# A change to a kernel

A Trainium2 kernel in Tile for eight cores. Each change is traced through the code before it is run; then its result is given, and at the end why.

## The inputs

From the reference program:

~~~python
kernel_name = 'mk_seq_preln_d1_jaxref_r4_0068f0'
~~~

The reference program's inputs, by name, type and shape, before any split over the cores:

~~~text
L0_attn_x_in: bfloat16 [4, 2048, 256]
L0_attn_W_in: bfloat16 [256, 512]
L0_attn_W_x: bfloat16 [256, 288]
L0_attn_W_dt: bfloat16 [256, 256]
L0_attn_b_dt: bfloat16 [256]
L0_attn_A_log: bfloat16 [256, 16]
L0_attn_D_param: bfloat16 [256]
L0_attn_W_out: bfloat16 [256, 256]
L0_attn_ln_g: bfloat16 [256]
L0_attn_ln_b: bfloat16 [256]
L0_ffn_W_r: bfloat16 [256, 256]
L0_ffn_W_k: bfloat16 [256, 256]
L0_ffn_W_v: bfloat16 [256, 256]
L0_ffn_mu_r: bfloat16 [256]
L0_ffn_mu_k: bfloat16 [256]
~~~

## The kernel

This version passes the check below. Lines that stand in the diff are not repeated here, as marked.

~~~python
from contextlib import ExitStack
import numpy as np
from concourse import bass, mybir
from concourse.libnrt import (
    PhysicalAddress,
    get_dma_mask_from_physical,
    logical_to_physical_core_id,
)
F32 = mybir.dt.float32
BF = mybir.dt.bfloat16
AF = mybir.ActivationFunctionType
OP = mybir.AluOpType
B, L, D, N = 4, 2048, 256, 16
EPS = 1e-5
CH = [256, 512, 512, 512, 256]
NCH = len(CH)
ST = [sum(CH[:k]) for k in range(NCH)]
TM = max(CH)
HM = TM // 2
def input_shard_spec():
    return {
        "L0_attn_x_in": (("core_a", "core_b"), None, None),
        "L0_attn_W_dt": (None, "hbm"),
        "L0_attn_b_dt": ("hbm",),
        "L0_attn_A_log": ("hbm", None),
        "L0_attn_D_param": ("hbm",),
    }
def _routes(arm):
    rank = arm.logical % 8
    first = arm.logical - rank
    out = {}
    for r in range(8):
        ph = logical_to_physical_core_id(first + r, arm.node_id_4 & 1, trn_type="TRN2")
        out[r] = (PhysicalAddress.from_phys(ph), get_dma_mask_from_physical(arm.pa.phys, ph))
    return rank, out
def _pick(mask, n):
    m, k = 0, 0
    for e in range(16):
        if mask >> e & 1 and k < n:
            m |= 1 << e
            k += 1
    return m
def kernel(tc, ins, outs):
    nc = tc.nc
    x = ins["L0_attn_x_in"][0]
    W_in, W_x, W_dt = ins["L0_attn_W_in"], ins["L0_attn_W_x"], ins["L0_attn_W_dt"]
    out = outs[0]
    ident_np = np.eye(128, dtype=np.float32)
    mask_np = (np.arange(128)[:, None] % 32 == np.arange(32)[None, :]).astype(np.float32)
    mask_np = np.repeat(mask_np, N, axis=1)
    consts = nc.inline_tensor(np.concatenate([ident_np, mask_np], 1).astype(mybir.dt.np(BF)), name="c_ident")
# ... lines 52 to 61 stand in the diff
        PST = es.enter_context(tc.psum_pool(name="pst", bufs=2))
        DR = es.enter_context(tc.tile_pool(name="dr", bufs=2, space=bass.MemoryType.DRAM))
        mm = nc.tensor.matmul
        V_, S_, G_ = nc.vector, nc.scalar, nc.gpsimd
        xt = P1.tile([128, L // 128, D], BF, name="xt")
        def load_x(a, b):
            nc.sync.dma_start(out=xt[:, a // 128:b // 128, :], in_=x[a:b, :].rearrange("(t p) d -> p t d", p=128))
        wx_n = P1.tile([128, 2, 288], BF, name="wx_n")
        win_n = P1.tile([128, 2, 256], BF, name="win_n")
        wdt = P1.tile([128, 2, 128], BF, name="wdt")
        wxo = P1.tile([128, 2, 128], BF, name="wxo")
        wzo = P1.tile([128, 2, 128], BF, name="wzo")
        bdt = P1.tile([128, 1], BF, name="bdt")
        alog = P1.tile([128, N], BF, name="alog")
# ... lines 76 to 91 stand in the diff
        mu = P1.tile([128, 2, 2], BF, name="mu")
        gb = P1.tile([128, 2, 256], BF, name="gb")
        gcol = P1.tile([128, 2], BF, name="gcol")
        xo = P1.tile([128, L // 256, D], BF, name="xo")
        wout_n = P1.tile([128, 2, 256], BF, name="wout_n")
        for nm in ("W_r", "W_k", "W_v"):
            wn[nm] = P1.tile([128, 2, 256], BF, name=f"n_{nm}")
        def late_loads():
            nc.sync.dma_start(out=wout_n[:], in_=ins["L0_attn_W_out"][:, :].rearrange("(c p) e -> p c e", p=128))
            nc.sync.dma_start(out=gb[:, 0, :], in_=ins["L0_attn_ln_g"][:].partition_broadcast(128))
            nc.sync.dma_start(out=gb[:, 1, :], in_=ins["L0_attn_ln_b"][:].partition_broadcast(128))
            nc.sync.dma_start(out=gcol[:], in_=ins["L0_attn_ln_g"][:].rearrange("(c p) -> p c", p=128))
            for nm in ("W_k", "W_r", "W_v"):
                nc.sync.dma_start(out=wn[nm][:], in_=ins["L0_ffn_" + nm][:, :].rearrange("(c p) e -> p c e", p=128))
            nc.sync.dma_start(out=mu[:, 0, :], in_=ins["L0_ffn_mu_r"][:].rearrange("(c p) -> p c", p=128))
            nc.sync.dma_start(out=mu[:, 1, :], in_=ins["L0_ffn_mu_k"][:].rearrange("(c p) -> p c", p=128))
            load_x(ST[2], L)
            for k in range(NCH):
                h = CH[k] // 2
                nc.sync.dma_start(out=xo[:, ST[k] // 256:(ST[k] + CH[k]) // 256, :], in_=x[bass.ds(dd * h + ST[k], h), :].rearrange("(t p) d -> p t d", p=128))
        hT = P1.tile([128, 2, L], BF, name="hT")
        yg = P1.tile([128, L], BF, name="yg")
        dl = P1.tile([128, L], F32, name="dl")
        uTz = []
        for i in range(2):
            t = P1.tile([128, 4, TM // 128, 128], BF, name=f"uTz{i}")
            V_.memset(t[:], 0.0)
            uTz.append(t)
        G = [P1.tile([128, 2, CH[k] // 2], BF, name=f"G{k}") for k in range(NCH)]
        HA = [P1.tile([128, 2], BF, name=f"HA{k}") for k in range(NCH)]
        G_.memset(HA[0][:], 0.0)
        OUTT = nc.dram_tensor("OUTT", [4 * L + 4 * TM, D], BF)
        OUT = [OUTT[4 * ST[k]:4 * (ST[k] + CH[k]), :].rearrange("(r t p) d -> r t p d", r=8, p=128) for k in range(NCH)]
        mh = P1.tile([128, TM // 128], F32, name="mh")
        V_.memset(mh[:], -0.5)
        def rstd(dst, var, nt, name):
            ve = P2.tile([128, TM // 128], F32, name="ve_" + name, tag="ve")
            V_.tensor_scalar(ve[:, 0:nt], var, EPS, None, op0=OP.add)
            G_.tensor_tensor(out=dst, in0=ve[:, 0:nt], in1=mh[:, 0:nt], op=OP.pow)
        def tp4(src, name):
            ps = PSH.tile([128, 2, 256], BF, name="ps_" + name, tag="h")
            for cc in range(2):
                for rc in range(2):
                    nc.tensor.transpose(ps[:, cc, rc * 128:(rc + 1) * 128], src[:, rc, cc * 128:(cc + 1) * 128], ident)
            return ps
        wxT = P1.tile([128, 2, 256], BF, name="wxT")
        winT = P1.tile([128, 2, 256], BF, name="winT")
        V = P1.tile([128, 2, 160], BF, name="V")
        Fw = P1.tile([128, 2, 160], BF, name="Fw")
# ... lines 141 to 203 stand in the diff
            nc.sync.dma_start(out=OUTT[4 * L:4 * L + 4 * TM, :].rearrange("(p q) d -> p q d", p=128), in_=zer[:, None, :].to_broadcast([128, nz, 256]))
            yield
        hd = {k: {} for k in range(NCH)}
        def headA(k):
            T = CH[k]
            nt, l0 = T // 128, ST[k]
# ... lines 210 to 253 stand in the diff
            nc.sync.dma_start(out=cdr[:, 0:T], in_=csb[:, 0:T])
            Cb = []
            for q in range(4):
                cq = PC.tile([128, 4, TM], BF, name=f"Cb{k}_{q}", tag="Cb")
# ... lines 258 to 285 stand in the diff
                if j % 2:
# ... lines 287 to 335 stand in the diff
                rank, rt = _routes(arm)
                for r in (rank, rank ^ 1):
                    pa, mk = rt[r]
                    off = ST[k] + (r % 2) * h
                    cc.remote_dma(G[k][:, rank % 2, :], yg[:, off:off + h], remote_sem=sem, pid=pa.pnc, routing_id=pa.rid, dma_engine_mask=mk)
            cc.wait_inc(sem, 32, acquire=[G[k][:]])
        def halo_exchange(cc, k, hl, sems):
            for arm in tc.SwitchCoreId([mybir.EngineType.Pool], n=256):
                rank, rt = _routes(arm)
                to = k + rank % 2
                if to < NCH:
                    pa, mk = rt[rank ^ 1]
                    cc.remote_dma(HA[to][:], hl[:], remote_sem=sems[to], pid=pa.pnc, routing_id=pa.rid, dma_engine_mask=mk)
                if rank % 2 or k:
                    cc.wait_inc(sems[k], 16, acquire=[HA[k][:]])
        def gather(cc, k, o, sem):
            for arm in tc.SwitchCoreId([mybir.EngineType.Pool], n=256):
                rank, rt = _routes(arm)
                pa, mk = rt[0]
                m = _pick(mk, 8)
                cc.remote_dma(OUT[k][rank].rearrange("t p d -> p t d"), o, remote_sem=sem, pid=pa.pnc, routing_id=pa.rid, dma_engine_mask=m)
                if rank == 0:
                    cc.wait_inc(sem, 64, acquire=[OUT[k]])
        def store(k):
            a, n = 4 * ST[k], 4 * CH[k]
# ... lines 361 to 377 stand in the diff
            mv2 = P2.tile([128, NM, 2], F32, name=f"tm2{k}", tag="tm2")
            rs2 = P2.tile([128, NM], F32, name=f"tr2{k}", tag="tr2")
            nm2 = P2.tile([128, NM], F32, name=f"tn2{k}", tag="tn2")
# ... lines 381 to 419 stand in the diff
                for c in range(2):
# ... lines 421 to 486 stand in the diff
~~~

## The check

Each version is built for the chip and then run in the instruction-level simulator with its race detector on. The run must end, and the outputs must be finite and agree with the reference within bounds. A version can fail by a data race, a semaphore race, a deadlock, NaN or inf, wrong values, a read of memory that it has not written, or a refusal by the build. The simulator fills memory that was never written with NaN and refuses most reads of bytes that still belong to an earlier tile. Tile gives a tile its slot at its first write; tiles of one tag take their slots in the order in which the code first writes them, while other ready work may be reordered; a deadlock over slots is found when the kernel is built.

## Change 1, to the kernel above

~~~diff
--- before.py
+++ after.py
@@ -52,10 +52,11 @@
     pid = nc.sync.partition_id()
     dd = pid % 2
     with ExitStack() as es:
+        es.enter_context(tc.manual_schedule())
         P1 = es.enter_context(tc.sbuf_pool(name="p1", bufs=1))
         P2 = es.enter_context(tc.sbuf_pool(name="p2", bufs=2))
-        P3 = es.enter_context(tc.sbuf_pool(name="p3", bufs=3))
-        PC = es.enter_context(tc.sbuf_pool(name="pc", bufs=6))
+        P3 = es.enter_context(tc.sbuf_pool(name="p3", bufs=4))
+        PC = es.enter_context(tc.sbuf_pool(name="pc", bufs=8))
         PSB = es.enter_context(tc.psum_pool(name="psb", bufs=2))
         PSY = es.enter_context(tc.psum_pool(name="psy", bufs=2))
         PSH = es.enter_context(tc.psum_pool(name="psh", bufs=2))
@@ -76,16 +77,16 @@
         cst = P1.tile([128, 128 + 32 * N], BF, name="cst")
         dbc = P1.tile([128, 128], BF, name="dbc")
         nc.scalar.dma_start(out=wx_n[:], in_=W_x[:, :].rearrange("(c p) e -> p c e", p=128))
+        nc.gpsimd.dma_start(out=cst[:], in_=consts[:, :])
         load_x(0, CH[0])
-        nc.gpsimd.dma_start(out=cst[:], in_=consts[:, :])
         nc.sync.dma_start(out=win_n[:], in_=W_in[:, 0:256].rearrange("(c p) e -> p c e", p=128))
         nc.sync.dma_start(out=wdt[:], in_=W_dt[:, :].rearrange("(c p) e -> p c e", p=128))
+        nc.sync.dma_start(out=bdt[:], in_=ins["L0_attn_b_dt"][:].rearrange("(p o) -> p o", o=1))
         nc.sync.dma_start(out=wxo[:], in_=W_in[:, bass.ds(dd * 128, 128)].rearrange("(c p) e -> p c e", p=128))
         nc.sync.dma_start(out=alog[:], in_=ins["L0_attn_A_log"][:, :])
-        nc.sync.dma_start(out=bdt[:], in_=ins["L0_attn_b_dt"][:].rearrange("(p o) -> p o", o=1))
+        nc.sync.dma_start(out=dbc[:], in_=ins["L0_attn_D_param"][:].partition_broadcast(128))
+        load_x(CH[0], ST[2])
         nc.sync.dma_start(out=wzo[:], in_=W_in[:, bass.ds(dd * 128 + 256, 128)].rearrange("(c p) e -> p c e", p=128))
-        load_x(CH[0], ST[2])
-        nc.sync.dma_start(out=dbc[:], in_=ins["L0_attn_D_param"][:].partition_broadcast(128))
         ident = cst[:, 0:128]
         mask = cst[:, 128:128 + 32 * N].rearrange("p (l n) -> p l n", n=N)
         wn = {}
@@ -141,63 +142,45 @@
         wxD = P1.tile([128, 2, 128], BF, name="wxD")
         Aneg = P1.tile([128, N], F32, name="Aneg")
         bdtf = P1.tile([128, 1], F32, name="bdtf")
-        def prep():
-            V_.tensor_copy(out=wxT[:], in_=tp4(wx_n, "wxT")[:])
-            S_.copy(out=winT[:], in_=tp4(win_n, "winT")[:])
-            vps = PSH.tile([128, 2, 128], F32, name="vps", tag="h")
-            for mc in range(2):
-                for kc in range(2):
-                    mm(vps[:, mc, :], lhsT=wxT[:, kc, mc * 128:(mc + 1) * 128], rhs=wdt[:, kc, :], start=kc == 0, stop=kc == 1)
-            V_.tensor_copy(out=V[:, :, 0:128], in_=vps[:])
-            G_.tensor_copy(out=V[:, :, 128:160], in_=wx_n[:, :, 256:288])
-            fps = PSH.tile([128, 2, 160], F32, name="fps", tag="h")
-            for mc in range(2):
-                for kc in range(2):
-                    mm(fps[:, mc, :], lhsT=winT[:, kc, mc * 128:(mc + 1) * 128], rhs=V[:, kc, :], start=kc == 0, stop=kc == 1)
-            V_.tensor_copy(out=Fw[:], in_=fps[:])
-            G_.tensor_copy(out=bdtf[:], in_=bdt[:])
-            S_.activation(out=Aneg[:], in_=alog[:], func=AF.Exp)
-            G_.tensor_scalar(Aneg[:], Aneg[:], -1.0, None, op0=OP.mult)
-            G_.tensor_tensor(out=wxD[:], in0=wxo[:], in1=dbc[:, None, :].to_broadcast([128, 2, 128]), op=OP.mult)
-        Wt = {}
+        muf = P1.tile([128, 2, 2], F32, name="muf")
+        mo = P1.tile([128, 2, 2], F32, name="mo")
+        gcf = P1.tile([128, 2], F32, name="gcf")
+        wst = P1.tile([128, 2, 6], F32, name="wst")
+        wmv = P1.tile([128, 2, 2], F32, name="wmv")
+        wo = P1.tile([128, 2, 256], BF, name="wo")
+        wog = P1.tile([128, 2, 256], BF, name="wog")
+        Dg = P1.tile([128, 2, 128], BF, name="Dg")
+        RA = P1.tile([128, 2, 256], BF, name="RA")
+        RB = P1.tile([128, 2, 256], BF, name="RB")
+        KA = P1.tile([128, 2, 256], BF, name="KA")
+        KB = P1.tile([128, 2, 256], BF, name="KB")
+        WV = P1.tile([128, 2, 256], BF, name="WV")
         def tail_prep():
-            late_loads()
-            yield
-            muf = P1.tile([128, 2, 2], F32, name="muf")
             G_.tensor_copy(out=muf[:], in_=mu[:])
-            mo = P1.tile([128, 2, 2], F32, name="mo")
             G_.tensor_scalar(mo[:], muf[:], -1.0, 1.0, op0=OP.mult, op1=OP.add)
-            gcf = P1.tile([128, 2], F32, name="gcf")
             G_.tensor_copy(out=gcf[:], in_=gcol[:])
             yield
-            wst = P1.tile([128, 2, 6], F32, name="wst")
-            wmv = P1.tile([128, 2, 2], F32, name="wmv")
             for c in range(2):
                 V_.bn_stats(out=wst[:, c, :], in_=wout_n[:, c, :])
                 V_.bn_aggr(out=wmv[:, c, :], in_=wst[:, c, :])
-            wo = P1.tile([128, 2, 256], BF, name="wo")
+                yield
             for c in range(2):
                 V_.tensor_scalar(wo[:, c, :], wout_n[:, c, :], wmv[:, c, 0:1], 0.5, op0=OP.subtract, op1=OP.mult)
-            wog = P1.tile([128, 2, 256], BF, name="wog")
-            G_.tensor_tensor(out=wog[:], in0=wo[:], in1=gb[:, 0:1, :].to_broadcast([128, 2, 256]), op=OP.mult)
-            Dg = P1.tile([128, 2, 128], BF, name="Dg")
+            yield
             for c in range(2):
+                G_.tensor_tensor(out=wog[:, c, :], in0=wo[:, c, :], in1=gb[:, 0, :], op=OP.mult)
                 G_.tensor_scalar(Dg[:, c, :], ident, gcf[:, c:c + 1], None, op0=OP.mult)
-            Wt.update(o=wo, og=wog, Dg=Dg)
-            yield
-            for i, nm in enumerate(("W_r", "W_k")):
+                yield
+            for i, (nm, a, b) in enumerate((("W_r", RA, RB), ("W_k", KA, KB))):
                 ps = tp4(wn[nm], nm)
-                a = P1.tile([128, 2, 256], BF, name=f"A_{nm}")
-                b = P1.tile([128, 2, 256], BF, name=f"B_{nm}")
+                yield
                 for kc in range(2):
                     V_.tensor_scalar(a[:, kc, :], ps[:, kc, :], muf[:, i, kc:kc + 1], None, op0=OP.mult)
                     S_.activation(out=b[:, kc, :], in_=ps[:, kc, :], func=AF.Copy, scale=mo[:, i, kc:kc + 1])
-                Wt[nm] = (a, b)
-                yield
+                    yield
             ps = tp4(wn["W_v"], "W_v")
-            v = P1.tile([128, 2, 256], BF, name="T_v")
-            V_.tensor_scalar(v[:], ps[:], 0.5, None, op0=OP.mult)
-            Wt["v"] = v
+            yield
+            V_.tensor_scalar(WV[:], ps[:], 0.5, None, op0=OP.mult)
             zer = P1.tile([128, 256], BF, name="zer")
             G_.memset(zer[:], 0.0)
             nz = 4 * TM // 128
@@ -210,44 +193,53 @@
             t0 = l0 // 128
             st = P2.tile([128, TM // 128, 6], F32, name=f"st{k}", tag="st")
             mv = P2.tile([128, TM // 128, 2], F32, name=f"mv{k}", tag="mv")
+            rs = P2.tile([128, TM // 128], F32, name=f"rs{k}", tag="rs")
+            nm = P2.tile([128, TM // 128], F32, name=f"nm{k}", tag="nm")
             for t in range(nt):
                 V_.bn_stats(out=st[:, t, :], in_=xt[:, t0 + t, :])
                 V_.bn_aggr(out=mv[:, t, :], in_=st[:, t, :])
-                yield
-            rs = P2.tile([128, TM // 128], F32, name=f"rs{k}", tag="rs")
+                if t % 2:
+                    yield
             rstd(rs[:, 0:nt], mv[:, 0:nt, 1], nt, f"a{k}")
-            nm = P2.tile([128, TM // 128], F32, name=f"nm{k}", tag="nm")
+            yield
             V_.scalar_tensor_tensor(nm[:, 0:nt], mv[:, 0:nt, 0], -1.0, rs[:, 0:nt], op0=OP.mult, op1=OP.mult)
             yield
             h = P2.tile([128, TM // 128, D], BF, name=f"h{k}", tag="h")
             tps = PSH.tile([128, 2, TM], BF, name=f"tps{k}", tag="h")
             for t in range(nt):
                 S_.activation(out=h[:, t, :], in_=xt[:, t0 + t, :], func=AF.Identity, scale=rs[:, t:t + 1], bias=nm[:, t:t + 1])
-                for c in range(2):
-                    nc.tensor.transpose(tps[:, c, t * 128:(t + 1) * 128], h[:, t, c * 128:(c + 1) * 128], ident)
-                yield
+                if t % 2:
+                    yield
+                if t % 2:
+                    for t2 in (t - 1, t):
+                        for c in range(2):
+                            nc.tensor.transpose(tps[:, c, t2 * 128:(t2 + 1) * 128], h[:, t2, c * 128:(c + 1) * 128], ident)
+            yield
             S_.copy(out=hT[:, 0, l0:l0 + T], in_=tps[:, 0, 0:T])
             V_.tensor_copy(out=hT[:, 1, l0:l0 + T], in_=tps[:, 1, 0:T])
-            ho = P2.tile([128, 2, HM], BF, name=f"ho{k}", tag="ho", bufs=3)
-            nc.sync.dma_start(out=ho[:, :, 0:T // 2], in_=hT[:, :, bass.ds(dd * (T // 2) + l0, T // 2)])
-            hd[k]["ho"] = ho
             yield
         def proj(ps, w, sl):
             for c in range(2):
                 mm(ps, lhsT=w(c), rhs=hT[:, c, sl], start=c == 0, stop=c == 1)
         def delta(ks):
-            for k in ks:
-                T, l0 = CH[k], ST[k]
-                sl = slice(l0, l0 + T)
-                dps = PSH.tile([128, TM], F32, name=f"dps{k}", tag="h")
-                proj(dps[:, 0:T], lambda c: Fw[:, c, 0:128], sl)
-                S_.activation(out=dl[:, sl], in_=dps[:, 0:T], func=AF.Softplus, bias=bdtf[:])
+            prev = None
+            for k in list(ks) + [None]:
+                if k is not None:
+                    T, l0 = CH[k], ST[k]
+                    dps = PSH.tile([128, TM], F32, name=f"dps{k}", tag="h")
+                    proj(dps[:, 0:T], lambda c: Fw[:, c, 0:128], slice(l0, l0 + T))
+                if prev is not None:
+                    p, ps = prev
+                    S_.activation(out=dl[:, ST[p]:ST[p] + CH[p]], in_=ps[:, 0:CH[p]], func=AF.Softplus, bias=bdtf[:])
+                prev = (k, dps)
+                if k is not None:
+                    yield
             yield
         def cpath(k):
             T, l0 = CH[k], ST[k]
-            sl = slice(l0, l0 + T)
             cps = PSH.tile([16, TM], F32, name=f"cps{k}", tag="h")
-            proj(cps[:, 0:T], lambda c: Fw[:, c, 144:160], sl)
+            proj(cps[:, 0:T], lambda c: Fw[:, c, 144:160], slice(l0, l0 + T))
+            yield
             csb = P2.tile([16, TM], BF, name=f"csb{k}", tag="csb")
             S_.copy(out=csb[:, 0:T], in_=cps[:, 0:T])
             cdr = DR.tile([16, TM], BF, name=f"cdr{k}", tag="cdr")
@@ -258,28 +250,39 @@
                 nc.sync.dma_start(out=cq[:, :, 0:T], in_=cdr[q * 4:(q + 1) * 4, 0:T].partition_broadcast(128))
                 Cb.append(cq)
             hd[k]["Cb"] = Cb
-            yield
-        def headB(k):
+            ho = P2.tile([128, 2, HM], BF, name=f"ho{k}", tag="ho", bufs=3)
+            nc.sync.dma_start(out=ho[:, :, 0:T // 2], in_=hT[:, :, bass.ds(dd * (T // 2) + l0, T // 2)])
+            hd[k]["ho"] = ho
+            yield
+        def bpath(k):
+            T = CH[k]
+            nt, l0 = T // 128, ST[k]
+            bps = PSH.tile([128, TM // 128, N], F32, name=f"bps{k}", tag="h")
+            for t in range(nt):
+                for c in range(2):
+                    mm(bps[:, t, :], lhsT=hT[:, c, l0 + t * 128:l0 + (t + 1) * 128], rhs=Fw[:, c, 128:144], start=c == 0, stop=c == 1)
+            yield
+            bsb = P2.tile([128, TM // 128, N], BF, name=f"bsb{k}", tag="bsb")
+            S_.copy(out=bsb[:, 0:nt], in_=bps[:, 0:nt])
+            yield
+            Dm = P2.tile([128, TM // 128, 32, N], BF, name=f"Dm{k}", tag="Dm")
+            V_.tensor_tensor(out=Dm[:, 0:nt], in0=mask[:, None].to_broadcast([128, nt, 32, N]), in1=bsb[:, 0:nt, None, :].to_broadcast([128, nt, 32, N]), op=OP.mult)
+            hd[k].update(Dm=Dm)
+            yield
+        def upath(k):
             T = CH[k]
             nt, l0 = T // 128, ST[k]
             sl = slice(l0, l0 + T)
-            bps = PSH.tile([128, TM // 128, N], F32, name=f"bps{k}", tag="h")
-            for t in range(nt):
-                for c in range(2):
-                    mm(bps[:, t, :], lhsT=hT[:, c, l0 + t * 128:l0 + (t + 1) * 128], rhs=Fw[:, c, 128:144], start=c == 0, stop=c == 1)
-            bsb = P2.tile([128, TM // 128, N], BF, name=f"bsb{k}", tag="bsb")
-            S_.copy(out=bsb[:, 0:nt], in_=bps[:, 0:nt])
-            Dm = P2.tile([128, TM // 128, 32, N], BF, name=f"Dm{k}", tag="Dm")
-            V_.tensor_tensor(out=Dm[:, 0:nt], in0=mask[:, None].to_broadcast([128, nt, 32, N]), in1=bsb[:, 0:nt, None, :].to_broadcast([128, nt, 32, N]), op=OP.mult)
-            yield
             xps = PSH.tile([128, TM], F32, name=f"xps{k}", tag="h")
             proj(xps[:, 0:T], lambda c: wxo[:, c, :], sl)
+            yield
             u = P2.tile([128, TM], BF, name=f"u{k}", tag="u")
             V_.tensor_tensor(out=u[:, 0:T], in0=dl[:, sl], in1=xps[:, 0:T], op=OP.mult)
             yield
             ups = PSH.tile([128, TM // 128, 128], BF, name=f"ups{k}", tag="h")
             for t in range(nt):
                 nc.tensor.transpose(ups[:, t, :], u[:, t * 128:(t + 1) * 128], ident)
+            yield
             uz = uTz[k % 2]
             for j in range(4):
                 r = slice(32 * j, 32 * j + 32)
@@ -287,49 +290,67 @@
                     S_.copy(out=uz[r, j, 0:nt], in_=ups[r, 0:nt])
                 else:
                     V_.tensor_copy(out=uz[r, j, 0:nt], in_=ups[r, 0:nt])
-            hd[k].update(Dm=Dm, uz=uz)
+                if j == 1:
+                    yield
+            hd[k].update(uz=uz)
             yield
         def zpath(k):
             T, l0 = CH[k], ST[k]
-            sl = slice(l0, l0 + T)
             zps = PSH.tile([128, TM], F32, name=f"zps{k}", tag="h")
-            proj(zps[:, 0:T], lambda c: wzo[:, c, :], sl)
+            proj(zps[:, 0:T], lambda c: wzo[:, c, :], slice(l0, l0 + T))
+            yield
             zt = P2.tile([128, TM], BF, name=f"zt{k}", tag="zt")
             S_.activation(out=zt[:, 0:T], in_=zps[:, 0:T], func=AF.Tanh, scale=0.5)
+            yield
             sz = P2.tile([128, TM], BF, name=f"sz{k}", tag="sz")
             V_.scalar_tensor_tensor(sz[:, 0:T], zt[:, 0:T], 1.0, zps[:, 0:T], op0=OP.add, op1=OP.mult)
             hd[k]["sz"] = sz
             yield
-        hprev = {}
-        def scan(k):
-            T = CH[k]
-            nt, l0 = T // 128, ST[k]
-            sl = slice(l0, l0 + T)
+        STEPS = [(k, n) for k in range(NCH) for n in range(N)]
+        dAs, bps_, hss, hcs, yps_ = {}, {}, {}, {}, {}
+        def s_exp(s):
+            k, n = STEPS[s]
+            T, l0 = CH[k], ST[k]
+            dA = P3.tile([128, TM], F32, name=f"dA{k}_{n}", tag="dA")
+            S_.activation(out=dA[:, 0:T], in_=dl[:, l0:l0 + T], func=AF.Exp, scale=Aneg[:, n:n + 1])
+            dAs[s] = dA
+        def s_b(s):
+            k, n = STEPS[s]
             H = hd[k]
-            yps = PSY.tile([128, TM], F32, name=f"yps{k}", tag="y")
-            for c in range(2):
-                mm(yps[:, 0:T], lhsT=wxD[:, c, :], rhs=hT[:, c, sl], start=c == 0, stop=False)
-            for n in range(N):
-                dA = P3.tile([128, TM], F32, name=f"dA{k}_{n}", tag="dA")
-                S_.activation(out=dA[:, 0:T], in_=dl[:, sl], func=AF.Exp, scale=Aneg[:, n:n + 1])
-                bp = PSB.tile([128, TM], F32, name=f"bp{k}_{n}", tag="b")
-                for t in range(nt):
-                    for j in range(4):
-                        o = t * 128 + j * 32
-                        mm(bp[:, o:o + 32], lhsT=H["uz"][:, j, t, :], rhs=H["Dm"][:, t, :, n], start=True, stop=True)
-                if n % 2 == 0:
-                    hs = P2.tile([128, 2, TM], BF, name=f"hs{k}_{n}", tag=f"hs{n // 2}")
-                init = 0.0 if k == 0 else hprev[n]
-                V_.tensor_tensor_scan(hs[:, n % 2, 0:T], dA[:, 0:T], bp[:, 0:T], init, op0=OP.mult, op1=OP.add)
-                hprev[n] = hs[:, n % 2, T - 1:T]
-                if n % 2 == 1:
-                    hc = P3.tile([128, 2, TM], BF, name=f"hc{k}_{n}", tag="hc")
-                    G_.tensor_tensor(out=hc[:, :, 0:T], in0=hs[:, :, 0:T], in1=H["Cb"][n // 4][:, n % 4 - 1:n % 4 + 1, 0:T], op=OP.mult)
-                    for i in range(2):
-                        mm(yps[:, 0:T], lhsT=ident, rhs=hc[:, i, 0:T], start=False, stop=(n == N - 1 and i == 1))
-                yield
-            V_.tensor_tensor(out=yg[:, sl], in0=yps[:, 0:T], in1=H["sz"][:, 0:T], op=OP.mult)
-            yield
+            bp = PSB.tile([128, TM], F32, name=f"bp{k}_{n}", tag="b")
+            for t in range(CH[k] // 128):
+                for j in range(4):
+                    o = t * 128 + j * 32
+                    mm(bp[:, o:o + 32], lhsT=H["uz"][:, j, t, :], rhs=H["Dm"][:, t, :, n], start=True, stop=True)
+            bps_[s] = bp
+        def s_scan(s):
+            k, n = STEPS[s]
+            T = CH[k]
+            if n % 2 == 0:
+                hss[s // 2] = P2.tile([128, 2, TM], BF, name=f"hs{k}_{n}", tag=f"hs{n // 2}")
+            hs = hss[s // 2]
+            init = 0.0 if k == 0 else hss[(s - N) // 2][:, n % 2, CH[k - 1] - 1:CH[k - 1]]
+            V_.tensor_tensor_scan(hs[:, n % 2, 0:T], dAs.pop(s)[:, 0:T], bps_.pop(s)[:, 0:T], init, op0=OP.mult, op1=OP.add)
+        def s_cmul(p):
+            k, n = STEPS[2 * p]
+            T = CH[k]
+            hc = P3.tile([128, 2, TM], BF, name=f"hc{k}_{n}", tag="hc", bufs=3)
+            G_.tensor_tensor(out=hc[:, :, 0:T], in0=hss[p][:, :, 0:T], in1=hd[k]["Cb"][n // 4][:, n % 4:n % 4 + 2, 0:T], op=OP.mult)
+            hcs[p] = hc
+        def s_yacc(p):
+            k, n = STEPS[2 * p]
+            T = CH[k]
+            if n == 0:
+                yps = PSY.tile([128, TM], F32, name=f"yps{k}", tag="y")
+                for c in range(2):
+                    mm(yps[:, 0:T], lhsT=wxD[:, c, :], rhs=hT[:, c, ST[k]:ST[k] + T], start=c == 0, stop=False)
+                yps_[k] = yps
+            hc = hcs.pop(p)
+            for i in range(2):
+                mm(yps_[k][:, 0:T], lhsT=ident, rhs=hc[:, i, 0:T], start=False, stop=(n == N - 2 and i == 1))
+        def s_yg(k):
+            T = CH[k]
+            V_.tensor_tensor(out=yg[:, ST[k]:ST[k] + T], in0=yps_.pop(k)[:, 0:T], in1=hd[k]["sz"][:, 0:T], op=OP.mult)
         def pair_exchange(cc, k, sem):
             h = CH[k] // 2
             for arm in tc.SwitchCoreId([mybir.EngineType.Pool], n=256):
@@ -361,17 +382,12 @@
             off = ((pid + 7) // 8) * (4 * L - a) + a
             nc.sync.dma_start(out=out[:, ST[k]:ST[k] + CH[k], :], in_=OUTT[bass.ds(off, n), :].rearrange("(b q) d -> b q d", b=B))
         def tail(cc, k):
-            H = hd[k]
             HT = CH[k] // 2
             nt = HT // 128
             NM = HM // 128
-            ho = H["ho"]
-            wo, wog, Dg, (RA, RB), (KA, KB), WV = Wt["o"], Wt["og"], Wt["Dg"], Wt["W_r"], Wt["W_k"], Wt["v"]
+            ho = hd[k]["ho"]
+            Gk = G[k]
             xb = P2.tile([128, NM, D], F32, name=f"xb{k}", tag="xb")
-            x0 = ST[k] // 256
-            G_.tensor_tensor(out=xb[:, 0:nt], in0=xo[:, x0:x0 + nt, :], in1=gb[:, 1:2, :].to_broadcast([128, nt, 256]), op=OP.add)
-            yield
-            Gk = G[k]
             var = P2.tile([128, NM], F32, name=f"va{k}", tag="va")
             rs = P2.tile([128, NM], F32, name=f"tr{k}", tag="tr")
             st2 = P2.tile([128, NM, 6], F32, name=f"ts2{k}", tag="ts2")
@@ -381,39 +397,53 @@
             x1 = P2.tile([128, NM, D], F32, name=f"x1{k}", tag="x1")
             sq = P2.tile([128, D], BF, name=f"sq{k}", tag="sq")
             h2 = P2.tile([128, NM, D], BF, name=f"h2{k}", tag="h2")
+            hl = P2.tile([128, 2], BF, name=f"hl{k}", tag="hl")
+            h2T = P2.tile([128, 2, HM + 1], BF, name=f"h2T{k}", tag="h2T")
+            kr = P2.tile([128, 2, HM], BF, name=f"kr{k}", tag="kr")
+            kq = P2.tile([128, 2, HM], BF, name=f"kq{k}", tag="kq")
+            tr = P2.tile([128, NM, D], F32, name=f"trr{k}", tag="trr")
+            of = P2.tile([128, NM, D], F32, name=f"of{k}", tag="of")
+            o = P2.tile([128, NM, D], BF, name=f"o{k}", tag="o")
+            x0 = ST[k] // 256
+            G_.tensor_tensor(out=xb[:, 0:nt], in0=xo[:, x0:x0 + nt, :], in1=gb[:, 1:2, :].to_broadcast([128, nt, 256]), op=OP.add)
             rv = PST.tile([128, NM, D], F32, name=f"rv{k}", tag="t")
             rg = PST.tile([128, NM, D], F32, name=f"rg{k}", tag="t")
-            for t in range(nt):
-                cs = slice(t * 128, (t + 1) * 128)
-                for ps, w, dg in ((rv, wo, None), (rg, wog, Dg)):
+            for ps, w, dg in ((rv, wo, None), (rg, wog, Dg)):
+                for t in range(nt):
+                    cs = slice(t * 128, (t + 1) * 128)
                     for e in range(2):
                         mm(ps[:, t, :], lhsT=Gk[:, e, cs], rhs=w[:, e, :], start=e == 0, stop=False)
                     for c in range(2):
                         mm(ps[:, t, c * 128:(c + 1) * 128], lhsT=ho[:, c, cs], rhs=ident if dg is None else dg[:, c, :], start=False, stop=c == 1)
+            yield
+            for t in range(nt):
                 S_.activation(out=sq[:], in_=rv[:, t, :], func=AF.Square, scale=1.0 / 16.0, accum_out=var[:, t:t + 1])
             yield
             rstd(rs[:, 0:nt], var[:, 0:nt], nt, f"b{k}")
+            yield
             for t in range(nt):
                 V_.scalar_tensor_tensor(x1[:, t, :], rg[:, t, :], rs[:, t:t + 1], xb[:, t, :], op0=OP.mult, op1=OP.add)
                 V_.bn_stats(out=st2[:, t, :], in_=x1[:, t, :])
                 V_.bn_aggr(out=mv2[:, t, :], in_=st2[:, t, :])
+                if t == nt - 1:
+                    rstd(rs2[:, 0:nt], mv2[:, 0:nt, 1], nt, f"c{k}")
                 yield
-            rstd(rs2[:, 0:nt], mv2[:, 0:nt, 1], nt, f"c{k}")
             V_.scalar_tensor_tensor(nm2[:, 0:nt], mv2[:, 0:nt, 0], -1.0, rs2[:, 0:nt], op0=OP.mult, op1=OP.mult)
+            for t in range(nt):
+                S_.activation(out=h2[:, t, :], in_=x1[:, t, :], func=AF.Identity, scale=rs2[:, t:t + 1], bias=nm2[:, t:t + 1])
+            yield
             hps = PST.tile([128, 2, HM], BF, name=f"hps{k}", tag="t")
             for t in range(nt):
-                S_.activation(out=h2[:, t, :], in_=x1[:, t, :], func=AF.Identity, scale=rs2[:, t:t + 1], bias=nm2[:, t:t + 1])
                 for c in range(2):
                     nc.tensor.transpose(hps[:, c, t * 128:(t + 1) * 128], h2[:, t, c * 128:(c + 1) * 128], ident)
             yield
-            hl = P2.tile([128, 2], BF, name=f"hl{k}", tag="hl")
             S_.copy(out=hl[:], in_=hps[:, :, HT - 1])
-            h2T = P2.tile([128, 2, HM + 1], BF, name=f"h2T{k}", tag="h2T")
             S_.copy(out=h2T[:, :, 1:HT + 1], in_=hps[:, :, 0:HT])
             halo_exchange(cc, k, hl, cc.sems[2 * NCH:])
+            yield
+            yield
             G_.tensor_copy(out=h2T[:, :, 0], in_=HA[k][:])
-            for _ in range(4):
-                yield
+            yield
             kps = PST.tile([128, 2, HM], F32, name=f"kps{k}", tag="t")
             for m in range(2):
                 ms = slice(m * 128, (m + 1) * 128)
@@ -421,66 +451,130 @@
                     mm(kps[:, m, 0:HT], lhsT=KA[:, c, ms], rhs=h2T[:, c, 1:HT + 1], start=c == 0, stop=False)
                 for c in range(2):
                     mm(kps[:, m, 0:HT], lhsT=KB[:, c, ms], rhs=h2T[:, c, 0:HT], start=False, stop=c == 1)
-            kr = P2.tile([128, 2, HM], BF, name=f"kr{k}", tag="kr")
+            rr = PST.tile([128, NM, D], F32, name=f"rr{k}", tag="t")
+            for t in range(nt):
+                for c in range(2):
+                    mm(rr[:, t, :], lhsT=h2T[:, c, 1 + t * 128:129 + t * 128], rhs=RA[:, c, :], start=c == 0, stop=False)
+                for c in range(2):
+                    mm(rr[:, t, :], lhsT=h2T[:, c, t * 128:128 + t * 128], rhs=RB[:, c, :], start=False, stop=c == 1)
+            yield
             S_.activation(out=kr[:, :, 0:HT], in_=kps[:, :, 0:HT], func=AF.Relu)
-            kq = P2.tile([128, 2, HM], BF, name=f"kq{k}", tag="kq")
+            yield
             V_.tensor_tensor(out=kq[:, :, 0:HT], in0=kr[:, :, 0:HT], in1=kr[:, :, 0:HT], op=OP.mult)
-            yield
-            rr = PST.tile([128, NM, D], F32, name=f"rr{k}", tag="t")
-            for t in range(nt):
-                for c in range(2):
-                    mm(rr[:, t, :], lhsT=h2T[:, c, 1 + t * 128:129 + t * 128], rhs=RA[:, c, :], start=c == 0, stop=False)
-                for c in range(2):
-                    mm(rr[:, t, :], lhsT=h2T[:, c, t * 128:128 + t * 128], rhs=RB[:, c, :], start=False, stop=c == 1)
-            tr = P2.tile([128, NM, D], F32, name=f"trr{k}", tag="trr")
             S_.activation(out=tr[:, 0:nt], in_=rr[:, 0:nt], func=AF.Tanh, scale=0.5)
             yield
             vv = PST.tile([128, NM, D], F32, name=f"vv{k}", tag="t")
             for t in range(nt):
                 for m in range(2):
                     mm(vv[:, t, :], lhsT=kq[:, m, t * 128:(t + 1) * 128], rhs=WV[:, m, :], start=m == 0, stop=m == 1)
-            of = P2.tile([128, NM, D], F32, name=f"of{k}", tag="of")
+            yield
             V_.scalar_tensor_tensor(of[:, 0:nt], tr[:, 0:nt], 1.0, vv[:, 0:nt], op0=OP.add, op1=OP.mult)
-            o = P2.tile([128, NM, D], BF, name=f"o{k}", tag="o")
+            yield
             G_.tensor_tensor(out=o[:, 0:nt], in0=of[:, 0:nt], in1=x1[:, 0:nt, :], op=OP.add)
-            yield
             gather(cc, k, o[:, 0:nt, :], cc.sems[NCH + k])
             yield
-        def drain(*gens):
-            for g in gens:
-                for _ in g:
-                    pass
-        def chain(gs):
+        def start():
+            dum = P1.tile([128, 1], F32, name="dum")
+            S_.activation(out=dum[:], in_=mh[:, 0:1], func=AF.Softplus)
+            A = headA(0)
+            next(A), next(A)
+            xps_w = tp4(wx_n, "wxT")
+            V_.tensor_copy(out=wxT[:], in_=xps_w[:])
+            next(A)
+            wps = tp4(win_n, "winT")
+            S_.copy(out=winT[:], in_=wps[:])
+            vps = PSH.tile([128, 2, 128], F32, name="vps", tag="h")
+            for mc in range(2):
+                for kc in range(2):
+                    mm(vps[:, mc, :], lhsT=wxT[:, kc, mc * 128:(mc + 1) * 128], rhs=wdt[:, kc, :], start=kc == 0, stop=kc == 1)
+            G_.tensor_copy(out=V[:, :, 128:160], in_=wx_n[:, :, 256:288])
+            V_.tensor_copy(out=V[:, :, 0:128], in_=vps[:])
+            G_.tensor_copy(out=bdtf[:], in_=bdt[:])
+            next(A), next(A)
+            fps = PSH.tile([128, 2, 160], F32, name="fps", tag="h")
+            for mc in range(2):
+                for kc in range(2):
+                    mm(fps[:, mc, :], lhsT=winT[:, kc, mc * 128:(mc + 1) * 128], rhs=V[:, kc, :], start=kc == 0, stop=kc == 1)
+            V_.tensor_copy(out=Fw[:], in_=fps[:])
+            for _ in A:
+                pass
+            for _ in delta([0]):
+                pass
+            S_.activation(out=Aneg[:], in_=alog[:], func=AF.Exp)
+            G_.tensor_scalar(Aneg[:], Aneg[:], -1.0, None, op0=OP.mult)
+            for _ in cpath(0):
+                pass
+            late_loads()
+            U, Bp = upath(0), bpath(0)
+            next(U), next(Bp), next(U), next(Bp), next(U)
+            s_exp(0)
+            for _ in U:
+                pass
+            s_exp(1)
+            for _ in Bp:
+                pass
+            s_b(0)
+            G_.tensor_tensor(out=wxD[:], in0=wxo[:], in1=dbc[:, None, :].to_broadcast([128, 2, 128]), op=OP.mult)
+        def chain(*gs):
             for g in gs:
                 yield from g
+        def par(*gs):
+            gs = list(gs)
+            while gs:
+                gs = [g for g in gs if next(g, StopIteration) is not StopIteration]
+                yield
         with tc.collective(
             replica_groups=[list(range(8))],
             shared_outs=[g[:] for g in G] + [g[:] for g in HA] + [OUTT[:, :]],
             sems=3 * NCH,
         ) as cc:
-            prep()
-            drain(headA(0), delta([0]), cpath(0), headB(0))
-            sides = {
-                0: lambda: [zpath(0), headA(1), delta([1]), cpath(1), headB(1), zpath(1), tail_prep(), headA(2)],
-                1: lambda: [headA(3), headA(4), delta([2, 3, 4]), cpath(2), headB(2), zpath(2), tail(cc, 0)],
-                2: lambda: [cpath(3), headB(3), zpath(3), tail(cc, 1)],
-                3: lambda: [cpath(4), headB(4), zpath(4), tail(cc, 2)],
-                4: lambda: [tail(cc, 3)],
-            }
-            rate = {0: 2, 1: 2, 2: 1, 3: 1, 4: 1}
-            for k in range(NCH):
-                sd = chain(sides[k]())
-                main = scan(k)
-                done_m = done_s = False
-                while not (done_m and done_s):
-                    if not done_m:
-                        done_m = next(main, StopIteration) is StopIteration
-                    for _ in range(rate[k]):
-                        if not done_s:
-                            done_s = next(sd, StopIteration) is StopIteration
-                pair_exchange(cc, k, cc.sems[k])
-                if k >= 2:
-                    store(k - 2)
-            drain(tail(cc, NCH - 1))
+            start()
+            def first(k):
+                return k * N
+            streams = [
+                [0, 1, lambda: zpath(0)],
+                [0, 2, lambda: chain(headA(1), par(delta([1]), cpath(1), bpath(1)), upath(1), zpath(1))],
+                [4, 1, lambda: tail_prep()],
+                [first(1), 3, lambda: chain(headA(2), headA(3), headA(4), delta([2, 3, 4]), par(cpath(2), bpath(2)), upath(2), zpath(2))],
+                [first(2), 1, lambda: chain(par(cpath(3), bpath(3)), upath(3), zpath(3))],
+                [first(3), 1, lambda: chain(par(cpath(4), bpath(4)), upath(4), zpath(4))],
+            ]
+            LAG_C, LAG_Y, LAG_G, LAG_T = 1, 3, 4, 8
+            for k in range(NCH - 1):
+                streams.append([first(k + 1) - 1 + LAG_T, 1, lambda k=k: tail(cc, k)])
+            live = []
+            S = len(STEPS)
+            s = 0
+            while s < S + LAG_T or live:
+                if s + 2 < S:
+                    s_exp(s + 2)
+                if s + 1 < S:
+                    s_b(s + 1)
+                if s < S:
+                    s_scan(s)
+                q = s - LAG_C
+                if 0 <= q < S and q % 2 == 1:
+                    s_cmul(q // 2)
+                q = s - LAG_Y
+                if 0 <= q < S and q % 2 == 1:
+                    s_yacc(q // 2)
+                q = s - LAG_G
+                if 0 <= q < S and STEPS[q][1] == N - 1:
+                    k = STEPS[q][0]
+                    s_yg(k)
+                    pair_exchange(cc, k, cc.sems[k])
+                    if k >= 2:
+                        store(k - 2)
+                for st_ in streams:
+                    if st_[0] == s:
+                        live.append((st_[1], st_[2]()))
+                for e in list(live):
+                    for _ in range(e[0]):
+                        if next(e[1], StopIteration) is StopIteration:
+                            live.remove(e)
+                            break
+                s += 1
+            for _ in tail(cc, NCH - 1):
+                pass
             store(NCH - 2)
             store(NCH - 1)
~~~

### Trace

1. Hunks in order.
 - `tc.manual_schedule()` is entered; `P3` goes from 3 to 4 bufs and `PC` from 6 to 8.
 - The first loads are reordered on sync and Pool.
 - `prep` is removed. The tail weights become named P1 tiles, and `tail_prep` loses `late_loads()` and gains yields.
 - `headA`, `delta`, `cpath` gain yields; `ho` moves into `cpath`; `headB` splits into `bpath` and `upath` (PSUM tag `"h"`, 2 slots).
 - `scan` becomes `s_exp`, `s_b`, `s_scan`, `s_cmul`, `s_yacc`, `s_yg` over 80 `STEPS`.
 - `tail` is reordered (PST tag `"t"`, 2 slots).
 - `start()`, `chain`, `par` and the step loop with `streams` replace the old driver.

2. Space. `Cb` is 4*512*2 = 4096 B, so PC grows 24 to 32 KiB. `dA` grows 6 to 8 KiB, and `hc` stays at 3 by `bufs=3`. Estimate: P1 about 66 KiB, P2 about 83, P3 14, PC 32, near 195 KiB, plus a few KiB of padding. The Trainium skill's SBUF page gives about 208 KiB usable. PSUM remains four pools of 2 banks, and the largest tiles, such as `tps` (2*512*2 B), are 2 KiB. Closed.

3. Names. `Wt` is gone; `RA`, `RB`, `KA`, `KB`, `WV`, `wo`, `wog`, `Dg` are written by `tail_prep` under those names. It starts at step 4 at rate 1: wog at 8 and 9, `W_r` reads at 11 and 12, `W_k` at 14 and 15, `WV` at 17. The first `tail` starts at first(1)-1+8 = 23. `late_loads()` runs in `start()` ahead of both. `dum` reads `mh`, which is memset earlier. Closed.

4. `start()`, tag `"h"` in order: wxT, winT, vps, tps0, fps, dps0, cps0, xps0, bps0, ups0. vps needs wxT's slot, whose reader `V_.tensor_copy(out=wxT[:], ...)` is already issued. tps0 needs winT's (`S_.copy`, issued). fps needs vps's, copied into `V`. dps0 needs tps0's, copied inside `for _ in A`. The `next(U), next(Bp), next(U), next(Bp), next(U)` sequence issues u before ups0. `bdtf` and `Fw` precede the Softplus; `Aneg` is finished before `s_exp(0)`. Closed.

5. Scan pipeline. Step 0 issues exp 2, b 1, scan 0. Step 1 issues b 2, which needs the PSB slot of b 0; scan 0 was issued at step 0. `dA` holds s, s+1, s+2 in four slots. cmul p=0 is at s=2, yacc p=0 at s=4 beside cmul p=1; three `hc` slots suffice. The last pair of chunk 0 is cmul 16, yacc 18, and `s_yg(0)` is at 19. `stop` is at `n == N - 2`, the even member of the last pair. Middle: at s=16, `init` is `hss[0][:, 0, 255:256]`, the last column of chunk 0. Last: scan 79, yacc 82, yg 83, and the loop runs to 87. Closed.

6. Side stream k=1 (rate 2). Step 2 writes tps1 after zpath's `sz` was issued; hT copies come at step 3. At step 4 the first `par` round issues dps1, cps1, bps1: three tiles for two slots. Does bps1 lock up? It needs dps1's slot, freed by Softplus 1, issued in the second round of the same step. On ACT only exp 6 stands before it in that step, waiting at most for scan 2. Scan 2 needs b 2, issued on PE before bps1. Scan 4 needs b 4, issued at step 3. No engine-level cycle exists: PE waits for ACT, and ACT does not wait for PE past bps1. This is a forward wait in text order, safe if manual scheduling keeps order per engine. If it kept one global order, the build would find no slot. What `manual_schedule` enforces is not in the printed lines, so this remains a residual risk.

7. Remaining `"h"` traffic. Could a reader come two steps later, behind a scan that needs a later `s_b`? `W_r` is written at step 10 with its last read at 12. Stream 1 issues its last PSH tile, zps1, at step 8 and `sz` at 9, and stops at 10. `W_v` at 16 is read at 17 ahead of tps2 in `live` order. Stream 3 (rate 3): tps2 17, tps3 20, tps4 22, dps2 23, dps3 and dps4 with Softplus 2 between, cps2 and bps2 at 24 after Softplus 3 and 4, then xps, u, ups at 26, zps at 27, `sz` at 28. Each third tile follows its slot's last reader. s_b(32) at step 31 finds `uz` and `Dm` ready. Streams 4 and 5 run from 32 and 48 with uz finished eight steps in, well before 47 and 63. Closed.

8. Reused buffers. `uTz[0]` is rewritten at 27 after b 15 at step 14. Cb(2) is loaded at 25 after the last chunk 0 cmul at 16; Cb(3) at 33 after cmul at 32. ho3 at 33 takes ho0's slot, read by tail 0 at 23. sz2 at 28 follows `s_yg(0)` at 19. Each `hs` tag has two slots and the chunk before last is finished with. Closed.

9. `tail`. PST order is rv, rg, hps, kps, rr, vv. hps needs rv (Square, call 2); kps needs rg (x1, calls 4 and 5); rr needs hps (copies, call 8); vv at call 14 needs kps (Relu, call 12). All readers are issued first. With two row tiles there are 16 yields, so tail 1 spans 39 to 54 and tail 2 starts at 55. In rv, group t=1's start clears bits over its bank only after group t=0 is complete, so nothing of t=0 accumulates afterwards; the PSUM page of the Trainium skill says data is not cleared. Closed.

10. Collectives. pair_exchange 0 is issued at 19 after `s_yg`; tail 0 reads `G[0]` at 23. Even ranks wait for a halo that the odd peer sent one chunk earlier, odd ranks for the same chunk's, and Pool issues these in one common order. gather 0 (nt=1) is at step 37, store 0 at 51; gather 1 at 54, store 1 at 67; gather 2 at 70, store 2 at 83. gather 3 at 86 and gather 4 in the final loop precede the last two stores. No store is written ahead of its gather. Pool's waits need only work issued earlier on the peers. Closed.

11. Operands. Pool's compute touches only SBUF in the new lines (`wog`, `Dg`, `hc` and `V[:, :, 128:160]` among them). `sz` and `of` take one PSUM input each. `s_scan` has `dA` in SBUF and `bp` in PSUM. Closed.

12. Weighing. No certain fault was found. The riskiest new access is the first write of bps1 in the three-way `par`; it closes on Softplus 1, issued on ACT with no dependence on later PE work. The residual risk is a slot deadlock at build (D). The forecast is a pass.

Verdict before the run: it passes the check (chance of passing: 75 in 100).

### Result

The version passed the check.

## Why change 1 passed

A near version deadlocked:

~~~text
concourse.bass_interp.DeadlockException: Deadlock detected!
Tile Cb4_3_4043 (needed by I-4044, InstDMACopy from kernel.py::250) is waiting for a slot of tag 'Cb' of pool 'pc' (bufs=6); all of that tag's slots are held by Cb3_1_2226, Cb3_2_2228, Cb3_3_2230, Cb4_0_4037, Cb4_1_4039, Cb4_2_4041.
If the tiles on a line above must be live at the same time, raise bufs= for their tag or give some of them another tag.
Core 0, ins I-4046, InstDMACopy from kernel.py::254 deadlocked waiting for instruction I-4044, InstDMACopy from kernel.py::250 to start in instruction I-4046
[cut]
~~~

From that version to this one:

~~~diff
--- before.py
+++ after.py
@@ -57,5 +57,5 @@
         P2 = es.enter_context(tc.sbuf_pool(name="p2", bufs=2))
         P3 = es.enter_context(tc.sbuf_pool(name="p3", bufs=4))
-        PC = es.enter_context(tc.sbuf_pool(name="pc", bufs=6))
+        PC = es.enter_context(tc.sbuf_pool(name="pc", bufs=8))
         PSB = es.enter_context(tc.psum_pool(name="psb", bufs=2))
         PSY = es.enter_context(tc.psum_pool(name="psy", bufs=2))
~~~

The riskiest place is the prefetch of chunk 4's C tiles. The stream `[first(3), 1, ...]` starts at step 48, so `cpath(4)` writes its four `Cb` tiles at step 49. Chunk 2's last `s_cmul` is at 48, but chunk 3's run from 50 to 64, two steps per pair. Four Cb3 and four Cb4 tiles are therefore live together. `bufs=8` holds them.

With six slots, Cb4_2 must wait for Cb3_0 (last read at 52) and Cb4_3 for Cb3_1 (last read at 56). The message shows that state: Cb3_1 to Cb3_3 and Cb4_0 to Cb4_2 hold the slots, and I-4046 waits behind I-4044.

A late slot alone need not deadlock: with six slots, chunks 1 and 3 would also have waited for later multiplies. The likely closing link, cut from the message, is `store(0)`, written on sync at 51 behind Cb4_3. It reads `OUTT` at a runtime offset, so `gather(1)` at 54, which writes `OUTT`, probably waits for it. The `s_cmul` at 56 stands behind that gather on Pool, and Cb4_3 needs that `s_cmul`.

The deciding rule, from the message and code: a tile waits for a free slot of its tag, and under `tc.manual_schedule()` later DMAs on its queue wait behind it.

On a chip. No chip run of this version is shown, and a pass in the simulator leaves that open.

The trace in hindsight. The forecast was right, but no step closed the risk that the near version met. Step 2 counted PC's growth as space only, and step 8 dated the Cb(2) and Cb(3) loads without counting live slots or reaching Cb4. The needed count is eight at step 49.

Step 10 is false: "Pool's waits need only work issued earlier on the peers". By default `cc.wait_inc` executes nothing and holds no engine; Pool's sends and multiplies also need local work, likely including `store(0)` on sync.

Step 6 rested on an unseen rule of `manual_schedule`; the pass settles its doubt about a bps1 slot deadlock in the checker.

To carry over. When a hand-ordered pipeline prefetches the next chunk's tiles, count the tag's live tiles at that step; if one must wait for a later reader, follow what is queued behind its DMA and whether that reader depends on it.
